# A change to a kernel

A Trainium2 kernel in raw Bass. Each change is traced through the code before it is run; then its result is given, and at the end why.

## The inputs

From the reference program:

~~~python
kernel_name = 'mk_conv_preact_d2_conv_nchw32_r4_a6f6dc'
_drawn_inputs = setup_inputs
def setup_inputs(seed: int=0):
    np.random.seed(seed)
    _w = jnp.asarray
    def _rec_inputs():
        import jax
        import jax.numpy as jnp
        _gk = jax.random.key(seed)
        x = -0.0003482 + 1 * jax.random.normal(jax.random.fold_in(_gk, 1), (16, 32, 48, 48), jnp.float32)
        return x
    x = _rec_inputs()
    def _L0_conv_setup():
        import jax, jax.numpy as jnp
        import numpy as np
        K = 9
        PAD = 4
        N_OUT, C_IN = (32, 32)
        def _gaussian_kernels(weight, k):
            sx, sy = (weight[..., 0], weight[..., 1])
            rad = weight[..., 2] / 180.0 * jnp.pi
            c, s = (jnp.cos(rad), jnp.sin(rad))
            sx2, sy2 = (sx * sx, sy * sy)
            a = c * c * sx2 + s * s * sy2
            b = c * s * (sx2 - sy2)
            d = s * s * sx2 + c * c * sy2
            det = a * d - b * b
            ia, ib, id_ = (d / det, -b / det, a / det)
            ax = jnp.arange(k, dtype=jnp.float32) - k // 2
            xx = ax[None, :]
            yy = ax[:, None]
            q = ia[..., None, None] * (xx * xx) + 2.0 * ib[..., None, None] * (xx * yy) + id_[..., None, None] * (yy * yy)
            ker = jnp.exp(-0.5 * q)
            return ker / jnp.sum(ker, axis=(-2, -1), keepdims=True)
        key = jax.random.key(seed)
        k1, k2, k3, k4, k5 = jax.random.split(key, 5)
        x = jax.random.normal(k1, (16, C_IN, 48, 48), jnp.float32)
        sx = jax.random.uniform(k2, (N_OUT, C_IN), jnp.float32, 0.2, 4.0)
        sy = jax.random.uniform(k3, (N_OUT, C_IN), jnp.float32, 0.2, 4.0)
        th = jax.random.uniform(k4, (N_OUT, C_IN), jnp.float32, 0.0, 2.0 * np.pi)
        weight = jnp.stack([sx, sy, th], axis=-1)
        bias = jax.random.normal(k5, (N_OUT,), jnp.float32) * 0.01
        return {'x': x, 'weight': weight, 'bias': bias}
    _L0_conv_all = _L0_conv_setup()
    _L0_conv_in = {k: v for k, v in _L0_conv_all.items() if k in ('weight', 'bias')}
    del _L0_conv_all
    def _L1_conv_setup():
        import jax, jax.numpy as jnp
        import numpy as np
        key = jax.random.key(seed)
        k1, k2 = jax.random.split(key)
        x = jax.random.normal(k1, (8, 32, 63, 63), dtype=jnp.float32)
        weight = jax.random.normal(k2, (32, 32, 5, 5), dtype=jnp.float32)
        return {'x': x, 'weight': weight}
    _L1_conv_all = _L1_conv_setup()
    _L1_conv_in = {k: v for k, v in _L1_conv_all.items() if k in ('weight',)}
    del _L1_conv_all
    return {'x': x, 'L0_conv_weight': _L0_conv_in['weight'], 'L0_conv_bias': _L0_conv_in['bias'], 'L1_conv_weight': _L1_conv_in['weight']}
def setup_inputs(seed=0):
    import zlib
    import numpy as np
    out = dict(_drawn_inputs(seed))
    spreads = {}
    factors = {'L0_conv_bias': 8.0}
    for name, (base, spread) in spreads.items():
        noise = np.random.default_rng([zlib.crc32(name.encode()), seed]).standard_normal(out[name].shape)
        drawn = base * np.exp(spread * noise) if base else spread * noise
        out[name] = jnp.asarray(drawn.astype(out[name].dtype))
    for name, factor in factors.items():
        out[name] = (out[name] * factor).astype(out[name].dtype)
    return out
~~~

## The kernel

This version passes the check below.

~~~python
from contextlib import ExitStack
import numpy as np
import concourse.bass as bass
from concourse import mybir
ALU = mybir.AluOpType
ACT = mybir.ActivationFunctionType
AX_X = mybir.AxisListType.X
F32 = mybir.dt.float32
F16 = mybir.dt.float16
BF16 = mybir.dt.bfloat16
I32 = mybir.dt.int32
RMAX = bass.bass_isa.ReduceOp.max
P = 128
B, C, H, W = 16, 32, 48, 48
RB = P // C
T = H // RB
IMG = 2
NP = B // IMG
PAIR = T * IMG * W
GROUPS = 16
N_GROUP = (C // GROUPS) * H * W
U = W // 3
OUTN = T * IMG * U
STREAMS = (1, 2, 0, 3, 4)
K1, K2 = 9, 5
PAD1 = 4
G1, G2 = 3, 2
KB1, KB2 = 3, 2
U1, U2 = U + G1 - 1, U + G2 - 1
W1 = 3 * (U1 - 1) + 5
W2 = W + 4
R1, R2 = T * IMG, (T + 1) * IMG
X_SCALE = 64.0
W1_SCALE = 4096.0
W2_SCALE = 8192.0
G_FACTOR = (0.5, -0.5, 1 / 6, 1 / 6, 1.0)
EPS = 1e-5
ROUND = 12582912.0
TWO_PI = 6.2831850
NE = KB1 * RB
SPOS = {j: i + 1 for i, j in enumerate((3, 1, 2, 0, 4))}
PRESUM = (1, 2, 0, 4)
W2SRC = (5, 6, 0, 11, 0)
W2COUNT = (2, 4, 6, 8, 9)
SMALL = 10
XDMA, ZDMA = RB, 6
def table_constants():
    kr = np.arange(P)[:, None] // C
    e = np.arange(NE)[None, :]
    yy = (RB * (e // RB) - e % RB + kr - PAD1).astype(np.float32)
    mask = np.where(np.abs(yy) <= PAD1, 0.0, -1e30).astype(np.float32)
    grp = (np.arange(P) % C) // (C // GROUPS)
    gm = (grp[:, None] == grp[None, :]).astype(np.float32) / np.float32(N_GROUP)
    return np.concatenate([yy, yy * yy, mask, gm], axis=1).astype(np.float32)
def build(nc, x, w0, bias, w1, tables, out):
    with ExitStack() as ctx:
        def sb(name, shape, dt=F32):
            return ctx.enter_context(nc.sbuf_tensor(name, shape, dt))
        def sem(name):
            return ctx.enter_context(nc.semaphore(name))
        X = sb("X", [P, NP * PAIR])
        P1 = sb("P1", [P, R1, W1])
        Z = sb("Z", [P, R2, W])
        P2 = sb("P2", [P, R2, W2])
        pre = {1: sb("pre1", [P, 4, R1 * U1]), 2: sb("pre2", [P, 4, R2 * U2])}
        s32 = {1: sb("s32_1", [P, 5, R1 * U1]), 2: sb("s32_2", [P, 5, R2 * U2])}
        hi = {1: sb("hi1", [P, 5, R1, U1], F16), 2: sb("hi2", [P, 5, R2, U2], F16)}
        lo = {1: sb("lo1", [P, 5, R1, U1], F16), 2: sb("lo2", [P, 5, R2, U2], F16)}
        wh = {1: sb("wh1", [P, 5, G1 * KB1 * P], F16), 2: sb("wh2", [P, 5, G2 * KB2 * P], F16)}
        wl = {1: sb("wl1", [P, 5, G1 * KB1 * P], F16), 2: sb("wl2", [P, 5, G2 * KB2 * P], F16)}
        m1b = {1: sb("m1b1", [P, OUTN]), 2: sb("m1b2", [P, OUTN])}
        psum_ = {1: sb("ps1", [P, OUTN]), 2: sb("ps2", [P, OUTN])}
        pdif = {1: sb("pd1", [P, OUTN]), 2: sb("pd2", [P, OUTN])}
        osc = {1: sb("osc1", [P, 4]), 2: sb("osc2", [P, 4])}
        bias_c = {1: sb("bias1", [P, 1]), 2: sb("bias2", [P, 1])}
        warm = sb("warm", [P, 1])
        junk = sb("junk", [P, 2, T * W], BF16)
        sums = {1: sb("sums1", [P, 4]), 2: sb("sums2", [P, 4])}
        mom = {1: sb("mom1", [P, 2, IMG]), 2: sb("mom2", [P, 2, IMG])}
        msq = {1: sb("msq1", [P, IMG]), 2: sb("msq2", [P, IMG])}
        var = {1: sb("var1", [P, IMG]), 2: sb("var2", [P, IMG])}
        vare = {1: sb("vare1", [P, IMG]), 2: sb("vare2", [P, IMG])}
        std = {1: sb("std1", [P, IMG]), 2: sb("std2", [P, IMG])}
        rcp = {1: sb("rcp1", [P, IMG]), 2: sb("rcp2", [P, IMG])}
        gsc = {1: sb("gsc1", [P, IMG]), 2: sb("gsc2", [P, IMG])}
        gof = {1: sb("gof1", [P, IMG]), 2: sb("gof2", [P, IMG])}
        tab = sb("tab", [P, 3 * NE + P])
        yy_t, yy2_t, mask_t = (tab[:, i * NE:(i + 1) * NE] for i in range(3))
        group_t = tab[:, 3 * NE:3 * NE + P]
        prm = sb("prm", [P, C, 3])
        turn = sb("turn", [P, 2, C])
        rnd = sb("rnd", [P, 2, C])
        rnd2 = sb("rnd2", [P, 2, C])
        frac = sb("frac", [P, 2, C])
        sc = sb("sc", [P, 2, C])
        scq = sb("scq", [P, 2, C])
        wq = sb("wq", [P, 2, C])
        q = sb("q", [P, 16, C])
        bt = sb("bt", [P, NE, C])
        ca = pre[2][:, :, 0:NE * C]
        ak = sb("ak", [P, 4, C])
        arg = sb("arg", [P, K1, NE * C])
        ker = arg
        gt = sb("gt", [P, 5, G1 * NE * C])
        ksg = sb("ksg", [P, G1, C])
        ksum = sb("ksum", [P, C])
        krec = sb("krec", [P, C])
        rs = sb("rs", [P, 5, C])
        NW2 = KB2 * RB
        stage = sb("stage", [P, C, NW2 * K2])
        g2t = sb("g2t", [P, 8, NW2, C])
        wmax = sb("wmax", [P, 1])
        wall = sb("wall", [P, 1])
        wclamp = sb("wclamp", [P, 1])
        wpow = sb("wpow", [P, 1], I32)
        winv = sb("winv", [P, 1], I32)
        wsj = sb("wsj", [P, 4])
        banks = ctx.enter_context(nc.psum_tensor("banks", [P, 8, 512], F32))
        BANK = {1: (0, 1, 2, 3, 4), 2: (5, 6, 0, 1, 2)}
        STAT = {1: banks[:, 7, 0:4], 2: banks[:, 7, 4:8]}
        x_loaded = sem("x_loaded")
        tab_loaded = sem("tab_loaded")
        prm_loaded = sem("prm_loaded")
        bias_loaded = sem("bias_loaded")
        stage_loaded = sem("stage_loaded")
        z_loaded = sem("z_loaded")
        stored = sem("stored")
        pads_zero = sem("pads_zero")
        stage_zero = sem("stage_zero")
        consts_set = sem("consts_set")
        sums_done = {1: sem("sums1_done"), 2: sem("sums2_done")}
        stat_mm = {1: sem("stat1_mm"), 2: sem("stat2_mm")}
        small = {1: sem("small1"), 2: sem("small2")}
        std_done = {1: sem("std1_done"), 2: sem("std2_done")}
        norm_done = {1: sem("norm1_done"), 2: sem("norm2_done")}
        pre_done = {1: sem("pre1_done"), 2: sem("pre2_done")}
        s_done = {1: sem("s1_done"), 2: sem("s2_done")}
        hi_done = {1: sem("hi1_done"), 2: sem("hi2_done")}
        lo_done = {1: sem("lo1_done"), 2: sem("lo2_done")}
        conv_mm = {1: sem("conv1_mm"), 2: sem("conv2_mm")}
        m1_read = {1: sem("m1_read1"), 2: sem("m1_read2")}
        mid_done = {1: sem("mid1_done"), 2: sem("mid2_done")}
        res_done = {1: sem("res1_done"), 2: sem("res2_done")}
        out_done = {1: sem("out1_done"), 2: sem("out2_done")}
        dve_w = sem("dve_w")
        pool_w = sem("pool_w")
        sin_done = sem("sin_done")
        exp_done = sem("exp_done")
        wh1_done = sem("wh1_done")
        wl1_done = sem("wl1_done")
        wh2_done = sem("wh2_done")
        wl2_done = sem("wl2_done")
        wmax_done = sem("wmax_done")
        def pair(n):
            return X[:, bass.ds(n * PAIR, PAIR)]
        def image(n, i):
            return pair(n).rearrange("p (t m x) -> p t m x", t=T, m=IMG)[:, :, i, :]
        def cols(n, v):
            return pair(n).rearrange("p (r u v) -> p (r u) v", u=U, v=3)[:, :, v]
        USED = {1: {0: (1, U1), 1: (1, U1 - 1), 2: (1, U1 - 1), 3: (0, U1), 4: (0, U1 - 1)},
                2: {0: (0, U2), 1: (0, U2), 2: (0, U2), 3: (0, U2), 4: (0, U2 - 1)}}
        NU = {1: U1, 2: U2}
        def dcol(c, k, j):
            lo_, hi_ = USED[c][j]
            return (P1 if c == 1 else P2)[:, :, 3 * lo_ + k:3 * (hi_ - 1) + k + 1:3]
        def tiles(buf, c, i, j):
            lo_, hi_ = USED[c][j]
            return buf[c][:, i, :].rearrange("p (r u) -> p r u", u=NU[c])[:, :, lo_:hi_]
        def half(buf, c, j):
            lo_, hi_ = USED[c][j]
            if j == 3 and c == 1:
                lo_, hi_ = 1, U1 - 1
            return buf[c][:, j, :, lo_:hi_]
        def full(c, j):
            if j == 3 and c == 1:
                return tiles(s32, 1, 3, 1)
            return tiles(s32, c, j, j)
        def tap2(k):
            return stage[:, :, :].rearrange("p o (e j) -> p e o j", j=K2)[:, :, :, K2 - 1 - k]
        def W2PARTS(j):
            return {0: ((0, tap2(0), 1), (1, tap2(3), 1)),
                    1: ((0, g2t[:, 1, :, :], 2), (1, g2t[:, 2, :, :], 2)),
                    2: ((0, g2t[:, 3, :, :], 3), (1, g2t[:, 4, :, :], 3)),
                    3: ((0, g2t[:, 7, :, :], 3), (1, g2t[:, 6, :, :], 3)),
                    4: ((0, tap2(2), 0),)}[j]
        block = ctx.enter_context(nc.Block())
        def wait(eng, s, v):
            if isinstance(v, int) and v <= 0:
                return
            eng.wait_ge(s, v)
        MARK = {}
        def pre_sum(nce, eng, c, n, i):
            j = PRESUM[i]
            a, b, op = ((1, 2, ALU.add), (1, 2, ALU.subtract), (0, 2, ALU.subtract), (4, 2, ALU.subtract))[i]
            if i == 0:
                eng.wait_ge(norm_done[c], IMG * (n + 1))
                wait(eng, s_done[c], 5 * n)
            nce.tensor_tensor(tiles(pre, c, i, j), dcol(c, a, j), dcol(c, b, j), op).then_inc(pre_done[c], 1)
        def addressed(eng):
            eng.nop(nofuse=True)
            eng.wait_ge(consts_set, 1)
        @block.sync
        def _(sp):
            def rows(dram, n):
                return dram[bass.ds(n * IMG, IMG)].rearrange("m c (t k) x -> k c t m x", k=RB)
            def load(n):
                for k in range(RB):
                    dst = pair(n)[k * C:(k + 1) * C].rearrange("p (t m x) -> p t m x", t=T, m=IMG)
                    sp.dma_start(dst, rows(x, n)[k]).then_inc(x_loaded, 16)
            def store(n):
                sp.wait_ge(out_done[2], 5 * n + 5)
                for k in range(RB):
                    src = pair(n)[k * C:(k + 1) * C].rearrange("p (t m x) -> p t m x", t=T, m=IMG)
                    sp.dma_start(rows(out, n)[k], src).then_inc(stored, 16)
            def shift(n):
                RW = IMG * W
                zf = Z[:, :, :].rearrange("p r x -> p (r x)")
                src = pair(n)
                sp.wait_ge(out_done[1], 5 * n + 5)
                wait(sp, norm_done[2], n)
                sp.dma_start(zf[C:P, 0:PAIR], src[0:P - C, :]).then_inc(z_loaded, 16)
                sp.dma_start(zf[0:C, RW:RW + PAIR], src[P - C:P, :]).then_inc(z_loaded, 16)
                ends = ((0, 0, 1), (1, T, H - 2), (2, T, H - 3), (3, T, 2))
                for k, t, r in ends:
                    kr, tr = r % RB, r // RB
                    sp.dma_start(zf[k * C:(k + 1) * C, t * RW:(t + 1) * RW],
                                 src[kr * C:(kr + 1) * C, tr * RW:(tr + 1) * RW]).then_inc(z_loaded, 16)
            PER = XDMA * 16
            for k in range(2):
                sp.dma_start(prm[k * C:(k + 1) * C], w0.rearrange("o c j -> c o j")).then_inc(prm_loaded, 16)
            load(0)
            sp.wait_ge(stage_zero, 1)
            for k in range(RB):
                sp.dma_start(stage[k * C:(k + 1) * C, :, k * K2:k * K2 + K2 * K2],
                             w1.rearrange("o c i j -> c o (i j)")).then_inc(stage_loaded, 16)
            for k in range(RB):
                sp.dma_start(bias_c[1][k * C:(k + 1) * C, :], bias.rearrange("(o i) -> o i", i=1)).then_inc(bias_loaded, 16)
            sp.wait_ge(x_loaded, PER)
            load(1)
            sp.wait_ge(x_loaded, 2 * PER)
            load(2)
            def step(n, prefetch, last=False):
                if prefetch:
                    sp.wait_ge(x_loaded, PER * (n + 3))
                    load(n + 3)
                if not last:
                    shift(n)
                if not (isinstance(n, int) and n == 0):
                    store(n - 1)
            step(0, True)
            step(1, True)
            with sp.Fori(2, NP - 3) as n:
                step(n, True)
            step(NP - 3, False)
            step(NP - 2, False)
            step(NP - 1, False)
            step(NP, False, last=True)
            sp.wait_ge(stored, 16 * RB * NP)
        @block.vector
        def _(dve):
            count = [0]
            def done(ins):
                count[0] += 1
                ins.then_inc(dve_w, 1)
            def stage_end():
                dve.wait_ge(dve_w, count[0])
            tt, ts, stt = nc.vector.tensor_tensor, nc.vector.tensor_scalar, nc.vector.scalar_tensor_tensor
            def angles():
                dve.wait_ge(prm_loaded, 16 * RB)
                done(ts(turn[:, 0, :], prm[:, :, 2], 1.0 / 360.0, None, ALU.mult))
                done(ts(turn[:, 1, :], prm[:, :, 2], 1.0 / 360.0, 0.25, ALU.mult, ALU.add))
                stage_end()
                done(ts(rnd[:, :, :], turn[:, :, :], ROUND, None, ALU.add))
                stage_end()
                done(ts(rnd2[:, :, :], rnd[:, :, :], -ROUND, None, ALU.add))
                stage_end()
                done(tt(frac[:, :, :], turn[:, :, :], rnd2[:, :, :], ALU.subtract))
                MARK["angle"] = count[0]
            def covariance():
                mul = ALU.mult
                done(tt(wq[:, 0, :], prm[:, :, 0], prm[:, :, 0], mul))
                done(tt(wq[:, 1, :], prm[:, :, 1], prm[:, :, 1], mul))
                dve.wait_ge(sin_done, 1)
                done(tt(scq[:, :, :], sc[:, :, :], sc[:, :, :], mul))
                done(tt(q[:, 0, :], sc[:, 0, :], sc[:, 1, :], mul))
                stage_end()
                done(tt(q[:, 1, :], scq[:, 1, :], wq[:, 0, :], mul))
                done(tt(q[:, 2, :], scq[:, 0, :], wq[:, 1, :], mul))
                done(tt(q[:, 3, :], scq[:, 0, :], wq[:, 0, :], mul))
                done(tt(q[:, 4, :], scq[:, 1, :], wq[:, 1, :], mul))
                done(tt(q[:, 5, :], wq[:, 0, :], wq[:, 1, :], ALU.subtract))
                stage_end()
                done(tt(q[:, 6, :], q[:, 1, :], q[:, 2, :], ALU.add))
                done(tt(q[:, 7, :], q[:, 3, :], q[:, 4, :], ALU.add))
                done(tt(q[:, 8, :], q[:, 0, :], q[:, 5, :], mul))
                stage_end()
                done(tt(q[:, 9, :], q[:, 6, :], q[:, 7, :], mul))
                done(tt(q[:, 10, :], q[:, 8, :], q[:, 8, :], mul))
                stage_end()
                done(tt(q[:, 11, :], q[:, 9, :], q[:, 10, :], ALU.subtract))
                stage_end()
                done(nc.vector.reciprocal(q[:, 12, :], q[:, 11, :]))
                stage_end()
                done(stt(q[:, 13, :], q[:, 7, :], -0.5, q[:, 12, :], mul, mul))
                done(tt(q[:, 14, :], q[:, 8, :], q[:, 12, :], mul))
                done(stt(q[:, 15, :], q[:, 6, :], -0.5, q[:, 12, :], mul, mul))
                stage_end()
            def exponents():
                mul = ALU.mult
                dve.wait_ge(tab_loaded, 16)
                def rows(v):
                    return v.unsqueeze(2).to_broadcast([P, NE, C])
                def chans(v):
                    return v.unsqueeze(1).to_broadcast([P, NE, C])
                cc = arg[:, PAD1, :].rearrange("p (e o) -> p e o", o=C)
                done(tt(cc, rows(yy2_t), chans(q[:, 15, :]), mul))
                done(tt(bt[:, :, :], rows(yy_t), chans(q[:, 14, :]), mul))
                for k in range(1, 5):
                    done(ts(ak[:, k - 1, :], q[:, 13, :], float(k * k), None, mul))
                stage_end()
                done(tt(cc, cc, rows(mask_t), ALU.add))
                stage_end()
                for k in range(1, 5):
                    done(tt(ca[:, k - 1, :].rearrange("p (e o) -> p e o", o=C), cc, chans(ak[:, k - 1, :]), ALU.add))
                stage_end()
                btf = bt[:, :, :].rearrange("p e o -> p (e o)")
                taps = iter(range(K1))
                def next_exponent():
                    t = next(taps, None)
                    if t == PAD1:
                        t = next(taps)
                    if t is not None:
                        k = t - PAD1
                        done(stt(arg[:, t, :], btf, float(k), ca[:, abs(k) - 1, :], mul, ALU.add))
                        if t % 3 == 2:
                            MARK["exponents", t // 3] = count[0]
                small_stats(1, 0, fill=next_exponent)
                for _ in range(K1):
                    next_exponent()
            def tap(k):
                return ker[:, :, :].rearrange("p (g k) e -> p g k e", k=3)[:, :, k, :]
            def gtv(i):
                return gt[:, i, :].rearrange("p (g e) -> p g e", g=G1)
            def kernel_sums():
                for g in range(G1):
                    dve.wait_ge(exp_done, g + 1)
                    done(tt(gtv(0)[:, g], tap(0)[:, g], tap(2)[:, g], ALU.add))
                    stage_end()
                    done(tt(gtv(1)[:, g], gtv(0)[:, g], tap(1)[:, g], ALU.add))
                    stage_end()
                    done(nc.vector.tensor_reduce(ksg[:, g, :], gtv(1)[:, g].rearrange("p (r o) -> p o r", o=C), AX_X, ALU.add))
                stage_end()
                done(tt(ksg[:, 0, :], ksg[:, 0, :], ksg[:, 1, :], ALU.add))
                stage_end()
                done(tt(ksum[:, :], ksg[:, 0, :], ksg[:, 2, :], ALU.add))
                stage_end()
                done(nc.vector.reciprocal(krec[:, :], ksum[:, :]))
                stage_end()
                for j in STREAMS:
                    done(ts(rs[:, j, :], krec[:, :], W1_SCALE * G_FACTOR[j], None, ALU.mult))
                stage_end()
            def kernel_stream(k):
                mul = ALU.mult
                j = STREAMS[k]
                if j == 2:
                    done(tt(gtv(2), tap(1), gtv(0), ALU.subtract))
                    stage_end()
                if j == 3:
                    done(stt(gtv(4), tap(1), 2.0, tap(0), mul, ALU.add))
                    stage_end()
                    done(stt(gtv(3), tap(2), 4.0, gtv(4), mul, ALU.add))
                    stage_end()
                src = {0: tap(0), 4: tap(2)}.get(j)
                if src is None:
                    done(tt(gt[:, j, :].rearrange("p (r o) -> p r o", o=C),
                            gt[:, j, :].rearrange("p (r o) -> p r o", o=C),
                            rs[:, j, :].unsqueeze(1).to_broadcast([P, G1 * NE, C]), mul))
                else:
                    for g in range(G1):
                        done(tt(gt[:, j, g * NE * C:(g + 1) * NE * C].rearrange("p (e o) -> p e o", o=C),
                                src[:, g, :].rearrange("p (e o) -> p e o", o=C),
                                rs[:, j, :].unsqueeze(1).to_broadcast([P, NE, C]), mul))
                MARK["scaled", k] = count[0]
            def layer2_largest():
                dve.wait_ge(stage_loaded, 16 * RB)
                done(nc.vector.tensor_reduce(wmax[:, :], stage[:, :, :].rearrange("p o e -> p (o e)"), AX_X, ALU.max,
                                             apply_absolute_value=True))
                MARK["largest2"] = count[0]
            def layer2_scale():
                dve.wait_ge(wmax_done, 1)
                done(ts(wclamp[:, :], wall[:, :], 1e-30, None, ALU.max))
                stage_end()
                done(ts(wpow[:, :], wclamp[:, :].bitcast(I32), 0x7F800000, None, ALU.bitwise_and))
                stage_end()
                done(ts(winv[:, :], wpow[:, :], -1.0, float(0x7F000000), ALU.mult, ALU.add))
                for f, v in enumerate((1.0, -1.0, 2.0, 4.0)):
                    done(ts(osc[2][:, f:f + 1], wpow[:, :].bitcast(F32), v / (X_SCALE * W2_SCALE), None, ALU.mult))
                stage_end()
                for f, v in enumerate((1.0, 0.5, -0.5, 1 / 6)):
                    done(ts(wsj[:, f:f + 1], winv[:, :].bitcast(F32), v * W2_SCALE, None, ALU.mult))
                stage_end()
                MARK["scale2"] = count[0]
            def low_layer2():
                m = 0
                for k in range(5):
                    j = STREAMS[k]
                    dve.wait_ge(pool_w, W2SRC[k])
                    for g, src, f in W2PARTS(j):
                        m += 1
                        dve.wait_ge(wh2_done, m)
                        sl = slice(g * NW2 * C, (g + 1) * NW2 * C)
                        stt(wl[2][:, j, sl].rearrange("p (e o) -> p e o", o=C), src, wsj[:, f:f + 1],
                            wh[2][:, j, sl].rearrange("p (e o) -> p e o", o=C), ALU.mult, ALU.subtract).then_inc(wl2_done, 1)
            def small_stats(c, n, fill=lambda: None):
                dve.wait_ge(stat_mm[c], n + 1)
                wait(dve, norm_done[c], IMG * n)
                nc.vector.tensor_copy(mom[c][:, :, :].rearrange("p a b -> p (a b)"), STAT[c]).then_inc(small[c], 1)
                mean, ex2 = mom[c][:, 0, :], mom[c][:, 1, :]
                at = SMALL * n
                fill()
                dve.wait_ge(small[c], at + 1)
                stt(msq[c][:, :], mean, -1.0, mean, ALU.mult, ALU.mult).then_inc(small[c], 1)
                fill()
                dve.wait_ge(small[c], at + 2)
                tt(var[c][:, :], ex2, msq[c][:, :], ALU.add).then_inc(small[c], 1)
                fill()
                dve.wait_ge(small[c], at + 3)
                ts(vare[c][:, :], var[c][:, :], 0.0, EPS, ALU.max, ALU.add).then_inc(small[c], 1)
                fill()
                fill()
                dve.wait_ge(std_done[c], n + 1)
                nc.vector.reciprocal(rcp[c][:, :], std[c][:, :]).then_inc(small[c], 1)
                fill()
                dve.wait_ge(small[c], at + 5)
                stt(msq[c][:, :], vare[c][:, :], 1.0 / (X_SCALE * X_SCALE), rcp[c][:, :], ALU.mult, ALU.mult).then_inc(small[c], 1)
                fill()
                dve.wait_ge(small[c], at + 6)
                tt(var[c][:, :], msq[c][:, :], rcp[c][:, :], ALU.mult).then_inc(small[c], 1)
                fill()
                dve.wait_ge(small[c], at + 7)
                ts(msq[c][:, :], var[c][:, :], -0.5, 1.5, ALU.mult, ALU.add).then_inc(small[c], 1)
                fill()
                dve.wait_ge(small[c], at + 8)
                tt(gsc[c][:, :], msq[c][:, :], rcp[c][:, :], ALU.mult).then_inc(small[c], 1)
                fill()
                dve.wait_ge(small[c], at + 9)
                stt(gof[c][:, :], mean, -1.0, gsc[c][:, :], ALU.mult, ALU.mult).then_inc(small[c], 1)
            def stream3(c, n):
                dve.wait_ge(norm_done[c], IMG * (n + 1))
                wait(dve, lo_done[c], 5 * n)
                tt(tiles(s32, c, 3, 3), dcol(c, 3, 3), dcol(c, 1, 3), ALU.subtract).then_inc(s_done[c], 1)
            def make_stream(c, n, i):
                j = PRESUM[i]
                dve.wait_ge(pre_done[c], 4 * n + i + 1)
                if i == 0:
                    dve.wait_ge(s_done[c], 5 * n + 1)
                a, t_, dst = tiles(s32, c, 3, j), tiles(pre, c, i, j), tiles(s32, c, j, j)
                if j == 1:
                    tt(dst, a, t_, ALU.subtract).then_inc(s_done[c], 1)
                elif j == 2:
                    stt(dst, t_, 3.0, a, ALU.mult, ALU.add).then_inc(s_done[c], 1)
                elif j == 0:
                    stt(dst, t_, 2.0, a, ALU.mult, ALU.add).then_inc(s_done[c], 1)
                else:
                    stt(dst, a, -2.0, t_, ALU.mult, ALU.add).then_inc(s_done[c], 1)
            def low_half(c, n, k):
                j = STREAMS[k]
                dve.wait_ge(hi_done[c], 5 * n + k + 1)
                tt(half(lo, c, j), full(c, j), half(hi, c, j), ALU.subtract).then_inc(lo_done[c], 1)
            def own_stream(c, n, i):
                pre_sum(nc.vector, dve, c, n, i)
                make_stream(c, n, i)
            def product(c, k):
                return banks[:, BANK[c][k], 0:OUTN]
            def middle(c, n):
                dve.wait_ge(conv_mm[c], 5 * n + 2)
                dve.wait_ge(m1_read[c], n + 1)
                wait(dve, res_done[c], 3 * n)
                stt(psum_[c][:, :], product(c, 1), osc[c][:, 0:1], m1b[c][:, :], ALU.mult, ALU.add).then_inc(mid_done[c], 1)
                stt(pdif[c][:, :], product(c, 1), osc[c][:, 1:2], m1b[c][:, :], ALU.mult, ALU.add).then_inc(mid_done[c], 1)
            def add_m0(c, n):
                dve.wait_ge(conv_mm[c], 5 * n + 3)
                dve.wait_ge(res_done[c], 3 * n + 1)
                stt(cols(n, 0), product(c, 2), osc[c][:, 0:1], cols(n, 0), ALU.mult, ALU.add).then_inc(out_done[c], 1)
            def add_m3(c, n):
                dve.wait_ge(conv_mm[c], 5 * n + 4)
                dve.wait_ge(res_done[c], 3 * n + 3)
                stt(cols(n, 1), product(c, 3), osc[c][:, 2:3], cols(n, 1), ALU.mult, ALU.add).then_inc(out_done[c], 1)
                stt(cols(n, 2), product(c, 3), osc[c][:, 3:4], cols(n, 2), ALU.mult, ALU.add).then_inc(out_done[c], 1)
                dve.wait_ge(out_done[c], 5 * n + 1)
                stt(cols(n, 0), product(c, 3), osc[c][:, 0:1], cols(n, 0), ALU.mult, ALU.add).then_inc(out_done[c], 1)
            def add_m4(c, n):
                dve.wait_ge(conv_mm[c], 5 * n + 5)
                dve.wait_ge(out_done[c], 5 * n + 3)
                stt(cols(n, 2), product(c, 4), osc[c][:, 0:1], cols(n, 2), ALU.mult, ALU.add).then_inc(out_done[c], 1)
            angles()
            covariance()
            exponents()
            stream3(1, 0)
            own_stream(1, 0, 0)
            kernel_sums()
            kernel_stream(0)
            low_half(1, 0, 0)
            kernel_stream(1)
            own_stream(1, 0, 1)
            own_stream(1, 0, 2)
            low_half(1, 0, 1)
            kernel_stream(2)
            low_half(1, 0, 2)
            kernel_stream(3)
            low_half(1, 0, 3)
            own_stream(1, 0, 3)
            kernel_stream(4)
            low_half(1, 0, 4)
            layer2_largest()
            dve.wait_ge(consts_set, 1)
            def streams_ahead(c, n):
                stream3(c, n)
                make_stream(c, n, 0)
                make_stream(c, n, 1)
                low_half(c, n, 0)
                make_stream(c, n, 2)
                low_half(c, n, 1)
                make_stream(c, n, 3)
            def step(n, prep, ahead, first=False, last=False):
                if first:
                    small_stats(1, 1)
                if last:
                    stream3(2, n - 1)
                    own_stream(2, n - 1, 0)
                    own_stream(2, n - 1, 1)
                    low_half(2, n - 1, 0)
                    own_stream(2, n - 1, 2)
                    low_half(2, n - 1, 1)
                    own_stream(2, n - 1, 3)
                elif not first:
                    streams_ahead(2, n - 1)
                if not first:
                    for k in range(2, 5):
                        low_half(2, n - 1, k)
                if last:
                    add_m3(2, n - 2)
                    add_m4(2, n - 2)
                if not last:
                    middle(1, n)
                if prep:
                    streams_ahead(1, n + 1)
                if not last:
                    add_m0(1, n)
                if prep:
                    low_half(1, n + 1, 2)
                if not last:
                    add_m3(1, n)
                if prep:
                    low_half(1, n + 1, 3)
                if ahead:
                    small_stats(1, n + 2)
                if not last:
                    add_m4(1, n)
                if prep:
                    low_half(1, n + 1, 4)
                if first:
                    layer2_scale()
                    low_layer2()
                if not last and not prep:
                    small_stats(2, n)
                if not first:
                    middle(2, n - 1)
                    add_m0(2, n - 1)
                if prep:
                    small_stats(2, n)
                if not first and (prep or last):
                    add_m3(2, n - 1)
                    add_m4(2, n - 1)
            step(0, True, True, first=True)
            step(1, True, True)
            with dve.Fori(2, NP - 2) as n:
                step(n, True, True)
            step(NP - 2, True, False)
            step(NP - 1, False, False)
            step(NP, False, False, last=True)
        @block.scalar
        def _(act):
            for k in range(2, RB):
                act.dma_start(prm[k * C:(k + 1) * C], w0.rearrange("o c j -> c o j")).then_inc(prm_loaded, 16)
            act.dma_start(tab[:, :], tables).then_inc(tab_loaded, 16)
            def channel_sums(c, n):
                if c == 1:
                    act.wait_ge(x_loaded, 16 * XDMA * (n + 1))
                else:
                    act.wait_ge(out_done[1], 5 * n + 5)
                wait(act, stat_mm[c], n)
                waste = junk[:, c - 1, :].rearrange("p (t x) -> p t x", t=T)
                for i in range(2 * IMG):
                    if i == 0:
                        wait(act, sums_done[c], 2 * IMG * n)
                        addressed(act)
                    else:
                        act.wait_ge(sums_done[c], 2 * IMG * n + i)
                        addressed(act)
                    nc.scalar.activation(waste, image(n, i % IMG), (ACT.Identity, ACT.Square)[i // IMG],
                                         accum_out=sums[c][:, i:i + 1]).then_inc(sums_done[c], 1)
            def standard_deviation(c, n):
                act.wait_ge(small[c], SMALL * n + 4)
                nc.scalar.activation(std[c][:, :], vare[c][:, :], ACT.Sqrt,
                                     scale=1.0 / (X_SCALE * X_SCALE)).then_inc(std_done[c], 1)
            def normalise1(n):
                act.wait_ge(small[1], SMALL * (n + 1))
                wait(act, s_done[1], 5 * n)
                wait(act, pre_done[1], 4 * n)
                act.wait_ge(pads_zero, 1)
                addressed(act)
                for i in range(IMG):
                    dst = P1[:, :, :].rearrange("p (t m) x -> p t m x", m=IMG)[:, :, i, PAD1:PAD1 + W]
                    nc.scalar.activation(dst, image(n, i), ACT.Identity, bias=gof[1][:, i:i + 1],
                                         scale=gsc[1][:, i:i + 1]).then_inc(norm_done[1], 1)
            def normalise2(n):
                act.wait_ge(small[2], SMALL * (n + 1))
                act.wait_ge(z_loaded, ZDMA * 16 * (n + 1))
                wait(act, s_done[2], 5 * n)
                wait(act, pre_done[2], 4 * n)
                for i in range(IMG):
                    src = Z[:, :, :].rearrange("p (t m) x -> p t m x", m=IMG)[:, :, i, :]
                    dst = P2[:, :, :].rearrange("p (t m) x -> p t m x", m=IMG)[:, :, i, :]
                    for d0, d1, ds_, s0, s1, ss in ((1, 1 + W, 1, 0, W, 1), (0, W2, W2 - 1, 1, 3, 1),
                                                    (W + 1, W + 3, 1, W - 2, W - 4, -1)):
                        ins = nc.scalar.activation(dst[:, :, d0:d1:ds_], src[:, :, s0:s1:ss], ACT.Identity,
                                                   bias=gof[2][:, i:i + 1], scale=gsc[2][:, i:i + 1])
                    ins.then_inc(norm_done[2], 1)
            def high_half(c, n, k):
                j = STREAMS[k]
                act.wait_ge(s_done[c], 5 * n + SPOS[j])
                wait(act, conv_mm[c], 5 * n + k + 1 - 5)
                nc.scalar.copy(half(hi, c, j), full(c, j)).then_inc(hi_done[c], 1)
            def read_m1(c, n):
                act.wait_ge(conv_mm[c], 5 * n + 1)
                wait(act, mid_done[c], 2 * n)
                nc.scalar.activation(m1b[c][:, :], banks[:, BANK[c][0], 0:OUTN], ACT.Identity,
                                     bias=bias_c[c][:, 0:1], scale=osc[c][:, 0:1]).then_inc(m1_read[c], 1)
            def high_kernel(k):
                j = STREAMS[k]
                act.wait_ge(dve_w, MARK["scaled", k])
                nc.scalar.copy(wh[1][:, j, :], gt[:, j, :]).then_inc(wh1_done, 1)
            def high_layer2():
                for k in range(5):
                    j = STREAMS[k]
                    act.wait_ge(pool_w, W2SRC[k])
                    act.wait_ge(dve_w, MARK["scale2"])
                    for g, src, f in W2PARTS(j):
                        ins = nc.scalar.mul(wh[2][:, j, g * NW2 * C:(g + 1) * NW2 * C].rearrange("p (e o) -> p e o", o=C),
                                            src, wsj[:, f:f + 1])
                        ins.then_inc(wh2_done, 1)
            act.wait_ge(dve_w, MARK["angle"])
            nc.scalar.activation(sc[:, :, :], frac[:, :, :], ACT.Sin, scale=TWO_PI).then_inc(sin_done, 1)
            channel_sums(1, 0)
            standard_deviation(1, 0)
            act.wait_ge(consts_set, 1)
            nc.scalar.activation(warm[:, :], bias_c[2][:, :], ACT.Exp)
            normalise1(0)
            for g in range(3):
                act.wait_ge(dve_w, MARK["exponents", g])
                nc.scalar.activation(ker[:, 3 * g:3 * g + 3, :], arg[:, 3 * g:3 * g + 3, :], ACT.Exp).then_inc(exp_done, 1)
            high_half(1, 0, 0)
            channel_sums(1, 1)
            high_kernel(0)
            high_kernel(1)
            high_half(1, 0, 1)
            high_half(1, 0, 2)
            high_kernel(2)
            high_half(1, 0, 3)
            high_kernel(3)
            high_half(1, 0, 4)
            high_kernel(4)
            act.wait_ge(bias_loaded, 16 * RB)
            def step(n, prep, ahead, first=False, last=False):
                if first:
                    standard_deviation(1, 1)
                if not first:
                    normalise2(n - 1)
                if prep:
                    normalise1(n + 1)
                if not first:
                    high_half(2, n - 1, 0)
                    high_half(2, n - 1, 1)
                if not last:
                    read_m1(1, n)
                if not first:
                    for k in range(2, 5):
                        high_half(2, n - 1, k)
                if ahead:
                    channel_sums(1, n + 2)
                if prep:
                    for k in range(4):
                        high_half(1, n + 1, k)
                if ahead:
                    standard_deviation(1, n + 2)
                if prep:
                    high_half(1, n + 1, 4)
                if not last:
                    channel_sums(2, n)
                if not last and not prep:
                    standard_deviation(2, n)
                if first:
                    high_layer2()
                if not first:
                    read_m1(2, n - 1)
                if prep:
                    standard_deviation(2, n)
            step(0, True, True, first=True)
            step(1, True, True)
            with act.Fori(2, NP - 2) as n:
                step(n, True, True)
            step(NP - 2, True, False)
            step(NP - 1, False, False)
            step(NP, False, False, last=True)
        @block.gpsimd
        def _(pool):
            nc.gpsimd.memset(stage[:, :, :], 0.0).then_inc(stage_zero, 1)
            nc.gpsimd.memset(P1[:, :, :], 0.0).then_inc(pads_zero, 1)
            for f, v in enumerate((1.0, -1.0, 2.0, 4.0)):
                nc.gpsimd.memset(osc[1][:, f:f + 1], v / (X_SCALE * W1_SCALE))
            nc.gpsimd.memset(bias_c[2][:, :], 0.0).then_inc(consts_set, 1)
            tt, ts = nc.gpsimd.tensor_tensor, nc.gpsimd.tensor_scalar
            count = [0]
            def done(ins):
                count[0] += 1
                ins.then_inc(pool_w, 1)
            def stage_end():
                pool.wait_ge(pool_w, count[0])
            def layer2_taps():
                marks = [0] * 5
                done(tt(g2t[:, 0, :, :], tap2(0), tap2(2), ALU.add))
                done(tt(g2t[:, 2, :, :], tap2(3), tap2(4), ALU.add))
                done(tt(g2t[:, 4, :, :], tap2(4), tap2(3), ALU.subtract))
                done(ts(g2t[:, 7, :, :], tap2(1), 2.0, None, ALU.mult))
                stage_end()
                done(tt(g2t[:, 1, :, :], g2t[:, 0, :, :], tap2(1), ALU.add))
                done(tt(g2t[:, 3, :, :], tap2(1), g2t[:, 0, :, :], ALU.subtract))
                stage_end()
                done(tt(g2t[:, 5, :, :], g2t[:, 7, :, :], tap2(0), ALU.add))
                done(ts(g2t[:, 0, :, :], tap2(2), 4.0, None, ALU.mult))
                stage_end()
                done(tt(g2t[:, 7, :, :], g2t[:, 5, :, :], g2t[:, 0, :, :], ALU.add))
                stage_end()
                done(ts(g2t[:, 5, :, :], tap2(4), 2.0, None, ALU.mult))
                stage_end()
                done(tt(g2t[:, 6, :, :], g2t[:, 5, :, :], tap2(3), ALU.add))
                assert count[0] == W2SRC[3], count[0]
            def pre_sums(c, n):
                for i in range(4):
                    pre_sum(nc.gpsimd, pool, c, n, i)
            def low_kernel(k):
                j = STREAMS[k]
                pool.wait_ge(wh1_done, k + 1)
                tt(wl[1][:, j, :], gt[:, j, :], wh[1][:, j, :], ALU.subtract).then_inc(wl1_done, 1)
            def residual(c, n):
                for i, (v, src) in enumerate(((0, psum_), (1, pdif), (2, psum_))):
                    if i == 0:
                        pool.wait_ge(mid_done[c], 2 * n + 1)
                        if c == 1:
                            pool.wait_ge(norm_done[1], IMG * (n + 1))
                        else:
                            pool.wait_ge(z_loaded, ZDMA * 16 * (n + 1))
                            pool.wait_ge(sums_done[2], 2 * IMG * (n + 1))
                    if i == 1:
                        pool.wait_ge(mid_done[c], 2 * n + 2)
                    addressed(pool)
                    tt(cols(n, v), cols(n, v), src[c][:, :], ALU.add).then_inc(res_done[c], 1)
            pool.wait_ge(pads_zero, 1)
            for k in range(5):
                low_kernel(k)
            def step(n, prep, first=False, last=False):
                if not first and not last:
                    pre_sums(2, n - 1)
                if prep:
                    pre_sums(1, n + 1)
                if not last:
                    residual(1, n)
                if first:
                    pool.wait_ge(dve_w, MARK["largest2"])
                    nc.gpsimd.partition_all_reduce(wall[:, :], wmax[:, :], P, RMAX).then_inc(wmax_done, 1)
                    layer2_taps()
                if not first:
                    residual(2, n - 1)
            step(0, True, first=True)
            step(1, True)
            with pool.Fori(2, NP - 1) as n:
                step(n, True)
            step(NP - 1, False)
            step(NP, False, last=True)
        @block.tensor
        def _(pe):
            KB = {1: KB1, 2: KB2}
            G = {1: G1, 2: G2}
            def stats(c, n):
                pe.wait_ge(sums_done[c], 2 * IMG * (n + 1))
                nc.tensor.matmul(STAT[c], group_t, sums[c][:, :], start=True, stop=True).then_inc(stat_mm[c], 1)
            def spans(c, j, g, b):
                if c == 2:
                    return (0, R1), (IMG * b, IMG * b + R1), (0, U)
                rows_out = ((IMG, R1), (0, R1), (0, R1 - IMG))[b]
                rows_in = ((0, R1 - IMG), (0, R1), (IMG, R1))[b]
                u0 = 1 if g == 0 and j != 4 else 0
                u1 = U - 1 if g == G1 - 1 and j != 0 else U
                return rows_out, rows_in, (u0, u1)
            def conv_stream(c, n, k, first=False):
                j = STREAMS[k]
                groups = 1 if (c == 2 and j == 4) else G[c]
                steps = [(g, b) for g in range(groups) for b in range(KB[c])]
                steps.sort(key=lambda gb: gb != ((1, 1) if c == 1 else (0, 0)))
                dst = banks[:, BANK[c][k], 0:OUTN].rearrange("p (r u) -> p r u", u=U)
                parts = ((wh, hi), (wh, lo), (wl, hi))
                for part, (wbuf, xbuf) in enumerate(parts):
                    if part == 0:
                        pe.wait_ge(hi_done[c], 5 * n + k + 1)
                        if first:
                            pe.wait_ge(wh1_done, k + 1)
                    if part == 1:
                        pe.wait_ge(lo_done[c], 5 * n + k + 1)
                    if part == 2 and first:
                        pe.wait_ge(wl1_done, k + 1)
                    for i, (g, b) in enumerate(steps):
                        block_at = b if c == 1 else KB2 - 1 - b
                        at = (g * KB[c] + block_at) * P
                        (o0, o1), (i0, i1), (u0, u1) = spans(c, j, g, b)
                        ins = nc.tensor.matmul(dst[:, o0:o1, u0:u1], wbuf[c][:, j, at:at + P],
                                               xbuf[c][:, j, i0:i1, g + u0:g + u1],
                                               start=(part == 0 and i == 0),
                                               stop=(part == 2 and i == len(steps) - 1))
                ins.then_inc(conv_mm[c], 1)
            def bank_free(c, n, k, final=False):
                if c == 1:
                    if k < 3:
                        wait(pe, out_done[2], 5 * (n - 2) + (1, 4, 5)[k])
                        if isinstance(n, int) and n == 1:
                            pe.wait_ge(*((m1_read[1], 1), (mid_done[1], 2), (out_done[1], 1))[k])
                    else:
                        wait(pe, out_done[1], 5 * (n - 1) + (4, 5)[k - 3])
                elif k == 0:
                    wait(pe, m1_read[2], n)
                elif k == 1:
                    wait(pe, mid_done[2], 2 * n)
                elif final:
                    pe.wait_ge(out_done[2], 5 * (n - 1) + (1, 4, 5)[k - 2])
                elif k == 2:
                    pe.wait_ge(m1_read[1], n + 2)
                elif k == 3:
                    pe.wait_ge(mid_done[1], 2 * (n + 2))
                else:
                    pe.wait_ge(out_done[1], 5 * (n + 1) + 1)
            def step(n, prep, ahead, first=False, last=False):
                if not last:
                    for k in range(5):
                        bank_free(1, n, k)
                        conv_stream(1, n, k, first)
                        if k == 0 and isinstance(n, int) and n == 1:
                            stats(2, 0)
                        if k == 3 and ahead:
                            stats(1, n + 2)
                if not first:
                    for k in range(5):
                        if isinstance(n, int) and n == 1:
                            parts = W2COUNT[k]
                            pe.wait_ge(wh2_done, parts)
                            pe.wait_ge(wl2_done, parts)
                        bank_free(2, n - 1, k, final=last)
                        conv_stream(2, n - 1, k)
                        if not last and k == (2 if prep else 1):
                            stats(2, n)
            pe.wait_ge(tab_loaded, 16)
            stats(1, 0)
            stats(1, 1)
            step(0, True, True, first=True)
            step(1, True, True)
            with pe.Fori(2, NP - 2) as n:
                step(n, True, True)
            step(NP - 2, True, False)
            step(NP - 1, False, False)
            step(NP, False, False, last=True)
def kernel(x, L0_conv_weight, L0_conv_bias, L1_conv_weight):
    import concourse.bacc as bacc
    from concourse.bass_utils import run_bass_kernel_spmd
    nc = bacc.Bacc("TRN2", target_bir_lowering=False, num_devices=1)
    arrays = {
        "x": np.ascontiguousarray(x),
        "w0": np.ascontiguousarray(L0_conv_weight),
        "bias": np.ascontiguousarray(L0_conv_bias),
        "w1": np.ascontiguousarray(L1_conv_weight),
        "tables": table_constants(),
    }
    args = [nc.dram_tensor(f"in_{k}", a.shape, mybir.dt.from_np(a.dtype), kind="ExternalInput").ap()
            for k, a in arrays.items()]
    out = nc.dram_tensor("out", (B, C, H, W), F32, kind="ExternalOutput").ap()
    build(nc, *args, out)
    r = run_bass_kernel_spmd(nc, [{f"in_{k}": a for k, a in arrays.items()}], core_ids=[0])
    return r.results[0]["out"]
~~~

## The check

Each version is built for the chip and then run in the instruction-level simulator with its race detector on. The run must end, and the outputs must be finite and agree with the reference within bounds. A version can fail by a data race, a semaphore race, a deadlock, NaN or inf, wrong values, a read of memory that it has not written, or a refusal by the build. The simulator fills memory that was never written with NaN and refuses most reads of bytes that still belong to an earlier tile. The race detector takes semaphore waits and drains, with what follows from them, as order. Queue order serves between TensorE's matmuls and transposes, except in the row-tile case below; on another engine it does not order a compute instruction's write after an earlier compute instruction's read, whatever the distance. It also counts as data races, when nothing orders them, two engines on one PSUM bank and 32-partition quadrant, reads included; two matmuls from different row tiles of one tiling mode into one bank and quadrant; and two Pool instructions in which different Q7 cores both read or both write the same 16 partitions, the cores being counted from each operand's start partition. A wait on an engine's compute instruction covers its earlier compute instructions. Most reads of SBUF or PSUM bytes last written under another tensor's name are refused, padding included.

## Change 1, to the kernel above

~~~diff
--- before.py
+++ after.py
@@ -511,8 +511,8 @@
             low_half(1, 0, 3)
             own_stream(1, 0, 3)
             kernel_stream(4)
+            small_stats(1, 1)
             low_half(1, 0, 4)
-            layer2_largest()
             dve.wait_ge(consts_set, 1)
             def streams_ahead(c, n):
                 stream3(c, n)
@@ -522,17 +522,17 @@
                 make_stream(c, n, 2)
                 low_half(c, n, 1)
                 make_stream(c, n, 3)
+            def streams_alone(c, n):
+                stream3(c, n)
+                own_stream(c, n, 0)
+                own_stream(c, n, 1)
+                low_half(c, n, 0)
+                own_stream(c, n, 2)
+                low_half(c, n, 1)
+                own_stream(c, n, 3)
             def step(n, prep, ahead, first=False, last=False):
-                if first:
-                    small_stats(1, 1)
                 if last:
-                    stream3(2, n - 1)
-                    own_stream(2, n - 1, 0)
-                    own_stream(2, n - 1, 1)
-                    low_half(2, n - 1, 0)
-                    own_stream(2, n - 1, 2)
-                    low_half(2, n - 1, 1)
-                    own_stream(2, n - 1, 3)
+                    streams_alone(2, n - 1)
                 elif not first:
                     streams_ahead(2, n - 1)
                 if not first:
@@ -543,7 +543,9 @@
                     add_m4(2, n - 2)
                 if not last:
                     middle(1, n)
-                if prep:
+                if first:
+                    streams_alone(1, 1)
+                elif prep:
                     streams_ahead(1, n + 1)
                 if not last:
                     add_m0(1, n)
@@ -553,13 +555,12 @@
                     add_m3(1, n)
                 if prep:
                     low_half(1, n + 1, 3)
-                if ahead:
-                    small_stats(1, n + 2)
                 if not last:
                     add_m4(1, n)
                 if prep:
                     low_half(1, n + 1, 4)
                 if first:
+                    layer2_largest()
                     layer2_scale()
                     low_layer2()
                 if not last and not prep:
@@ -567,6 +568,9 @@
                 if not first:
                     middle(2, n - 1)
                     add_m0(2, n - 1)
+                if ahead:
+                    dve.wait_ge(stat_mm[2], n + 1)
+                    small_stats(1, n + 2)
                 if prep:
                     small_stats(2, n)
                 if not first and (prep or last):
@@ -671,10 +675,9 @@
             high_kernel(3)
             high_half(1, 0, 4)
             high_kernel(4)
+            standard_deviation(1, 1)
             act.wait_ge(bias_loaded, 16 * RB)
             def step(n, prep, ahead, first=False, last=False):
-                if first:
-                    standard_deviation(1, 1)
                 if not first:
                     normalise2(n - 1)
                 if prep:
@@ -690,12 +693,8 @@
                 if ahead:
                     channel_sums(1, n + 2)
                 if prep:
-                    for k in range(4):
+                    for k in range(5):
                         high_half(1, n + 1, k)
-                if ahead:
-                    standard_deviation(1, n + 2)
-                if prep:
-                    high_half(1, n + 1, 4)
                 if not last:
                     channel_sums(2, n)
                 if not last and not prep:
@@ -704,6 +703,8 @@
                     high_layer2()
                 if not first:
                     read_m1(2, n - 1)
+                if ahead:
+                    standard_deviation(1, n + 2)
                 if prep:
                     standard_deviation(2, n)
             step(0, True, True, first=True)
@@ -772,7 +773,7 @@
             def step(n, prep, first=False, last=False):
                 if not first and not last:
                     pre_sums(2, n - 1)
-                if prep:
+                if prep and not first:
                     pre_sums(1, n + 1)
                 if not last:
                     residual(1, n)
@@ -855,8 +856,8 @@
                         conv_stream(1, n, k, first)
                         if k == 0 and isinstance(n, int) and n == 1:
                             stats(2, 0)
-                        if k == 3 and ahead:
-                            stats(1, n + 2)
+                    if first:
+                        stats(1, n + 2)
                 if not first:
                     for k in range(5):
                         if isinstance(n, int) and n == 1:
@@ -865,6 +866,8 @@
                             pe.wait_ge(wl2_done, parts)
                         bank_free(2, n - 1, k, final=last)
                         conv_stream(2, n - 1, k)
+                        if k == 2 and ahead:
+                            stats(1, n + 2)
                         if not last and k == (2 if prep else 1):
                             stats(2, n)
             pe.wait_ge(tab_loaded, 16)
~~~

### Trace

1. The diff, hunk by hunk.
 - DVE preamble: `small_stats(1, 1)` enters before `low_half(1, 0, 4)` (STAT[1] in bank 7, mom/var/gsc of layer 1). `layer2_largest()` leaves.
 - DVE: new helper `streams_alone`; the last step calls it with (2, n-1), unchanged in content.
 - DVE step 0 makes image pair 1's streams alone (pre1, s32_1, lo1; pre_done, s_done, lo_done).
 - DVE: `small_stats(1, n + 2)` moves from before `add_m4(1, n)` to after `add_m0(2, n - 1)`, behind `dve.wait_ge(stat_mm[2], n + 1)`. `layer2_largest()` now sits before `layer2_scale()`.
 - ACT: `standard_deviation(1, 1)` moves to the preamble, `standard_deviation(1, n + 2)` to after `read_m1(2, n - 1)`; the high halves run k=0..4 in one loop.
 - Pool: `pre_sums(1, 1)` dropped in step 0.
 - PE: `stats(1, n + 2)` goes after the layer 1 convolutions in step 0, otherwise after conv_stream(2, n-1, 2).

2. Preamble: can `small_stats(1, 1)` complete there? It needs stat_mm[1] >= 2. PE runs stats(1,0), stats(1,1) before any convolution; stats(1,1) needs sums_done[1] >= 8, from ACT `channel_sums(1, 1)`, after `high_half(1, 0, 0)`, which needs s_done[1] >= 2; own_stream(1,0,0) gives that earlier. It then needs std_done[1] >= 2. ACT reaches `standard_deviation(1, 1)` after high_half(1,0,4) (s_done 5) and high_kernel(4) (MARK scaled 4), both issued by DVE before the call. No cycle. The buffers: `wait(dve, norm_done[c], IMG * n)` gives norm_done[1] >= 2, so normalise1(0) has read gsc/gof, and small[1] had reached 10.

3. Does the lost `layer2_largest()` starve someone? Pool step 0 runs residual(1,0) and waits `MARK["largest2"]`, now reached after low_half(1,1,4). DVE before that needs only res_done[1] 1..3, which residual(1,0) supplies from mid_done. Pool then raises wmax_done; DVE `layer2_scale` proceeds; ACT `high_layer2` waits scale2 and pool_w; DVE `low_layer2` waits wh2_done. ACT arrives there after channel_sums(2,0), which needs out_done[1] >= 5, from add_m4(1,0), earlier on DVE. MARK is still filled in the vector block, traced before scalar and gpsimd. `layer2_largest` still waits stage_loaded, and Pool's taps inherit that through dve_w.

4. DVE step 0, `streams_alone(1, 1)`. stream3 waits norm_done[1] >= 4 and lo_done[1] >= 5, so hi_done 5 is implied and every reader of the old s32_1 is finished. normalise1(1) needs small[1] >= 20 (preamble), s_done 5, pre_done 4: met. pre_sum i=0 waits s_done[1] >= 5, which orders its write of pre1 after the earlier make_stream reads. make_stream waits pre_done 5..8 and s_done 6. low_half(1,1,0) needs hi_done 6; ACT gives it after read_m1(1,0) and channel_sums(1,2); the latter needs x_loaded 192 and stat_mm[1] >= 2. hi1 is rewritten only after conv_mm[1] >= k+1. All are met without anything later on DVE.

5. Who increments pre_done[1], and can counts mix? DVE makes 1..8; Pool makes 9 onward in step 1, where pre_sum(1,2) first waits norm_done[1] >= 6 and s_done[1] >= 10. The tenth s_done follows the DVE wait for pre_done 8. So the two incrementers are ordered, and so are the writes to pre1. P1 for pair 2 is written after s_done 10 and pre_done 8. Pool also lost its norm_done[1] >= 4 wait in step 0; residual(1,0) has its own `norm_done[1], IMG * (n + 1)` wait, which covers the ACT reads of pair 0. Closed.

6. Bank 7 is shared by STAT[1] and STAT[2]. The Trainium skill's PSUM page says that two engines on one bank and quadrant collide even at different columns, so every PE stats matmul must be ordered against every DVE copy. Step 0 write stats(1,2): waits sums_done[1] >= 12, from channel_sums(1,2), behind normalise1(1) on ACT, whose small[1] >= 20 wait covers the copy in small_stats(1,1). stats(1,1) against small_stats(1,0): channel_sums(1,1) lies behind normalise1(0), small >= 10.

7. Next writes: stats(2,0) in PE step 1 after conv_stream(1,1,0). Could DVE be copying STAT[1] for pair 2 then? The copy waits `stat_mm[2], n + 1` = 1 first, so both writes are over. Then small_stats(2,0) copies. The following write is stats(1,3) in step 1 at k==2: it needs sums_done[1] >= 16, from channel_sums(1,3), behind ACT normalise2(0), which waits small[2] >= 10; that DVE instruction follows both copies. Closed by `act.wait_ge(small[2], SMALL * (n + 1))`.

8. Middle trip n=3: PE stats(1,5), stats(2,3) back to back after conv_stream(2,2,2). stats(1,5) needs sums_done[1] 24, from ACT step 3 behind normalise2(2) (small[2] 30), after the copies of step 2. DVE copies wait stat_mm[2] >= 4 and stat_mm[1] >= 6. Ordered.
 Ends: n=5 is the last ahead trip. n=6 writes only stats(2,6), needing channel_sums(2,6) behind normalise2(5) (small[2] 60). n=7 writes stats(2,7) at k==1, behind normalise2(6), small[2] 70. Ordered.

9. Deadlock in step 0/1 around the new wait. DVE stops at stat_mm[2] >= 1. PE needs conv_stream(1,1,0): hi_done 6, lo_done 6 and m1_read[1] 1, all given; before it stats(1,2), given by ACT step 0. stats(2,0) needs sums_done[2] 4: ACT channel_sums(2,0) after high_half(1,1,4), which needs s_done[1] 10 and conv_mm[1] 5. conv(1,0) no longer has stats between its streams. All of it precedes the DVE stop, so it opens. Then std_done[1] 3 comes after ACT high_layer2, whose waits are already satisfied.

10. Deadlock for n=3. DVE before the stop: middle(2,2) needs m1_read[2] 3 and conv_mm[2] 12; add_m0(2,2) needs conv_mm[2] 13 and res_done[2] 7. ACT read_m1(2,2) follows channel_sums(2,3), which needs out_done[1] 20 from add_m4(1,3), earlier. PE conv 2 k=2 needs m1_read[1] 4, from ACT step 3. PE k=3 and k=4 come after the two stats and need mid_done[1] 8 and out_done[1] 16, both earlier on DVE. stats(2,3) needs sums_done[2] 16, given. ACT standard_deviation(1,5) then (2,3) match DVE's order small_stats(1,5), small_stats(2,3). DVE add_m3(2,2) and add_m4(2,2) come last; PE step 4 k=1 needs out_done[2] 5*2+4=14 from add_m3(2,2). No cycle.
 Pool: residual(2,2) needs sums_done[2] 12, z_loaded 288 and mid_done[2] 5, all earlier.

11. Reuse of layer 1 statistics: small_stats(1, n+2) waits norm_done[1] >= 2(n+2), given by normalise1(n+1) early in ACT step n; normalise1(n+2) in step n+1 waits small[1] 10(n+3), which DVE finishes in step n. sums1 is rewritten in step n+1 only after stat_mm[1] >= n+3. For n=6, normalise1(7) needs small[1] 80, from step 5. Closed.

12. Operands are the same instructions on the same engines; pre1 sums on the vector engine already occur for pair 0. No arithmetic changes, and no buffer is added.

13. Weighing: no race, cycle or changed value was found. The riskiest new access is the DVE copy of STAT[1] in bank 7 beside PE's stats(2, n); it is closed by `dve.wait_ge(stat_mm[2], n + 1)`, and the reverse side by ACT's wait on small[2] in normalise2. The forecast is a pass.

Verdict before the run: it passes the check (chance of passing: 91 in 100).

### Result

The version passed the check.

## Why change 1 passed

A near version failed with a data race:

~~~text
PsumBankConflict: PSUM bank conflict (core 0): DVE READ(banks) and the earlier PE WRITE(banks) both use PSUM bank 7, partitions 0-31, and nothing orders them: the earlier instruction is PE instruction #166 and engine DVE is only synchronized with PE instructions through #138.
Prior Instruction I-2293 :  PE Matmult wait:S[sums2_done]>=4 out=[dt.float32@banks_set+3588:[[4096, 128], [1, 4]]] in=[dt.float32@sums2_set:[[4, 128], [1, 4]], dt.float32@tab_set+36:[[164, 128], [1, 128]]] start_tensor_calc=True stop_tensor_calc=True tile_size=(128, 128) tile_position=(0, 0)  update:S[stat2_mm]++1
[cut]
~~~

From that version to this one:

~~~diff
--- before.py
+++ after.py
@@ -570,4 +570,5 @@
                     add_m0(2, n - 1)
                 if ahead:
+                    dve.wait_ge(stat_mm[2], n + 1)
                     small_stats(1, n + 2)
                 if prep:
~~~

`STAT[1]` and `STAT[2]` are columns of one PSUM bank, 7. The Trainium skill's PSUM page says that a PE write and a VectorE read on one bank and quadrant collide even at different columns, and the message applies that rule.

Before the change, `small_stats(1, n + 2)` preceded `add_m4(1, n)`. PE's `stats(2, n)` needs `channel_sums(2, n)`, which waits `out_done[1], 5 * n + 5`, reached only by that `add_m4`; so the write followed the copy. The change puts the copy after `add_m4`, which removes that protection.

`dve.wait_ge(stat_mm[2], n + 1)` restores order the other way: the copy starts after both matmuls. The next bank 7 write follows ACT's `normalise2`, whose wait on `small[2]` comes after both copies.

The near version lacks only this wait. Its message names the matmul with `wait:S[sums2_done]>=4`, which is `stats(2, 0)`, as PE #166, while DVE is synchronised through #138. The loops give those numbers: two stats, 135 matmuls of pair 0, then `stats(1, 2)` as #138; 27 matmuls of `conv_stream(1, 1, 0)`; then #166. The read is likely the `STAT[1]` copy for pair 2.

On a chip. No chip run of this version is shown, and a pass in the simulator leaves that open.

The trace in hindsight. The forecast was right. Step 7 decided it: it asked whether DVE could copy `STAT[1]` for pair 2 while `stats(2,0)` writes, and closed that with the added wait; it then closed the next write, `stats(1,3)`, by `small[2]`. Step 8 carried the same argument to a middle trip and the ends. Step 12 is false in one clause: not every instruction stays on its engine, since the four layer 1 `pre_sum` subtractions and additions for pair 1 move from Pool to the vector engine through `own_stream`; the slip did no harm, since step 5 had ordered them. The pass settles, for the simulator, the deadlock doubts of steps 2, 3, 9 and 10 and the mixed `pre_done[1]` incrementers of step 5. No step rested on left-out lines.

To carry over. When a statistics copy is moved past the instruction that released another engine's write to the same PSUM bank and quadrant, look for waits or drains, new or already there, that order the copy against every write of that engine to that bank and quadrant, on both sides and at other columns too.
